# A change to a kernel

A Trainium2 kernel in Tile for eight cores. Each change is traced through the code before it is run; then its result is given, and at the end why.

## The inputs

From the reference program:

~~~python
kernel_name = 'mk_adj_preln_d2_adj_512_3d8471'
def setup_float32(seed: int = 0):
    np.random.seed(seed)
    _w = jnp.asarray
    def _rec_inputs():
        import jax
        import jax.numpy as jnp
        _gk = jax.random.key(0)
        x = -0.0003929 + 0.9999 * jax.random.normal(jax.random.fold_in(_gk, 1), (64, 256, 512), jnp.float32)
        _a = jax.random.bernoulli(jax.random.fold_in(_gk, 2), 0.0625, (256, 256))
        _a = jnp.logical_or(_a, jnp.swapaxes(_a, -1, -2))
        _a = jnp.logical_or(_a, jnp.eye(256, dtype=bool))
        _af = _a.astype(jnp.float32)
        _af = _af * jax.random.uniform(jax.random.fold_in(_gk, 3), (256, 256), jnp.float32, 0.05, 1)
        adj = _af
        return x, adj
    x, adj = _rec_inputs()
    def _L0_gnn_setup():
        import jax, jax.numpy as jnp
        import numpy as np
        B, N, D, O = (8, 4096, 512, 512)
        key = jax.random.key(0)
        k1, k2, k3, k4 = jax.random.split(key, 4)
        x = jax.random.normal(k1, (B, N, D), dtype=jnp.float32)
        adj = jax.random.uniform(k2, (N, N), dtype=jnp.float32)
        weight = jax.random.normal(k3, (D, O), dtype=jnp.float32) * 0.02
        bias = jax.random.normal(k4, (O,), dtype=jnp.float32) * 0.02
        return {'x': x, 'adj': adj, 'weight': weight, 'bias': bias}
    _L0_gnn_all = _L0_gnn_setup()
    _L0_gnn_in = {k: v for k, v in _L0_gnn_all.items() if k in ('weight', 'bias', )}
    del _L0_gnn_all
    def _L1_gnn_setup():
        import jax, jax.numpy as jnp
        import numpy as np
        B, N, D, H = (4, 2048, 512, 8)
        HD = D // H
        key = jax.random.key(0)
        ks = jax.random.split(key, 10)
        x = jax.random.normal(ks[0], (B, N, D), dtype=jnp.float32)
        adj = (jax.random.uniform(ks[1], (N, N)) < 0.1).astype(jnp.float32)
        s = 1.0 / np.sqrt(D)
        Wq = jax.random.normal(ks[2], (D, D), dtype=jnp.float32) * s
        Wk = jax.random.normal(ks[3], (D, D), dtype=jnp.float32) * s
        Wv = jax.random.normal(ks[4], (D, D), dtype=jnp.float32) * s
        Wo = jax.random.normal(ks[5], (D, D), dtype=jnp.float32) * s
        bq = jnp.zeros((D,), jnp.float32)
        bk = jnp.zeros((D,), jnp.float32)
        bv = jnp.zeros((D,), jnp.float32)
        bo = jnp.zeros((D,), jnp.float32)
        return {'x': x, 'adj': adj, 'Wq': Wq, 'bq': bq, 'Wk': Wk, 'bk': bk, 'Wv': Wv, 'bv': bv, 'Wo': Wo, 'bo': bo}
    _L1_gnn_all = _L1_gnn_setup()
    _L1_gnn_in = {k: v for k, v in _L1_gnn_all.items() if k in ('Wq', 'bq', 'Wk', 'bk', 'Wv', 'bv', 'Wo', 'bo', )}
    del _L1_gnn_all
    return {
        "x": x,
        "adj": adj,
        "L0_gnn_weight": _L0_gnn_in["weight"],
        "L0_gnn_bias": _L0_gnn_in["bias"],
        "L1_gnn_Wq": _L1_gnn_in["Wq"],
        "L1_gnn_bq": _L1_gnn_in["bq"],
        "L1_gnn_Wk": _L1_gnn_in["Wk"],
        "L1_gnn_bk": _L1_gnn_in["bk"],
        "L1_gnn_Wv": _L1_gnn_in["Wv"],
        "L1_gnn_bv": _L1_gnn_in["bv"],
        "L1_gnn_Wo": _L1_gnn_in["Wo"],
        "L1_gnn_bo": _L1_gnn_in["bo"],
    }
def setup_inputs():
    return {k: jnp.asarray(v).astype(jnp.bfloat16) for k, v in setup_float32(0).items()}
~~~

## The kernel

This version passes the check below.

~~~python
from functools import partial
from concourse import mybir
from concourse.libnrt import PhysicalAddress, get_dma_mask_from_physical, logical_to_physical_core_id
from concourse.masks import make_identity
BF = mybir.dt.bfloat16
F32 = mybir.dt.float32
ALU = mybir.AluOpType
ACTF = mybir.ActivationFunctionType
EPS = 1e-5
NB = 8
LO, HI = 1e-30, 1e30
def input_shard_spec():
    return {"x": (("core_a", "core_b", "hbm"), None, None)}
class K:
    pass
PE, ACT, DVE, POOL = "pe", "act", "dve", "pool"
LAT = {PE: 0.22, ACT: 0.17, DVE: 0.13, POOL: 0.13}
class Buf:
    def __init__(self, tag):
        self.tag, self.ops, self.tile = tag, [], None
class Op:
    def __init__(self, eng, dur, fn, deps, allocs, batch, rel, alts):
        self.eng, self.dur, self.fn, self.deps, self.allocs, self.batch, self.rel = eng, dur, fn, deps, allocs, batch, rel
        self.alts = [(eng, dur, fn)] + list(alts)
        while hasattr(fn, "func"):
            fn = fn.func
        self.kind, self.wait = fn.__name__, len(deps)
        self.succ, self.height, self.start, self.end = [], 0.0, None, None
class Graph:
    def __init__(self, depth):
        self.ops, self.depth, self.filler = [], depth, None
    def op(self, eng, dur, fn, deps=(), allocs=(), uses=(), batch=0, rel=0.0, alts=()):
        o = Op(eng, dur, fn, [d for d in deps if d], list(allocs), batch, rel, alts)
        for d in o.deps:
            d.succ.append(o)
        for a in list(allocs) + list(uses):
            a.ops.append(o)
        self.ops.append(o)
        return o
    def order(self, offset, bias):
        for o in reversed(self.ops):
            o.height = o.dur + LAT[o.eng] + max((n.height for n in o.succ), default=0.0)
        for o in self.ops:
            o.key = offset[max(o.batch, 0)] - o.height + bias.get(o.kind, 0.0)
        free = {PE: 0.0, ACT: 0.0, DVE: 0.0, POOL: 0.0}
        turns, todo, out = {}, [o for o in self.ops if not o.wait], []
        while todo:
            cand = []
            for o in todo:
                least, blocked = o.rel, False
                for a in o.allocs:
                    t = turns.setdefault(a.tag, [])
                    n = self.depth[a.tag]
                    if len(t) >= n:
                        for u in t[len(t) - n].ops:
                            if u.end is None:
                                blocked = True
                                break
                            least = max(least, u.end + LAT[u.eng])
                    if blocked:
                        break
                if blocked:
                    continue
                best = None
                for eng, dur, fn in o.alts:
                    est = max([free[eng], least] + [d.end + (LAT[d.eng] if d.eng != eng else 0.06) for d in o.deps])
                    if best is None or est + dur < best[0] + best[2] - 0.1:
                        best = (est, eng, dur, fn)
                cand.append((best, o))
            first = min(c[0][0] for c in cand)
            way, o = min((c for c in cand if c[0][0] <= first + 0.05), key=lambda c: c[1].key)
            est, o.eng, o.dur, o.fn = way
            gap = est - free[PE]
            if o.eng == PE and self.filler and gap > 0.45:
                a = Buf("pA")
                t = turns.setdefault("pA", [])
                least = max([free[PE], 0.8] + [u.end + LAT[u.eng] for u in t[-self.depth["pA"]].ops if u.end is not None] if len(t) >= self.depth["pA"] else [free[PE], 0.8])
                clear = len(t) < self.depth["pA"] or all(u.end is not None for u in t[-self.depth["pA"]].ops)
                n = int((est - 0.1 - least) / 0.14)
                if clear and n > 0:
                    f = Op(PE, n * 0.14, partial(self.filler, n), [], [a], 0, 0.0, [])
                    f.start, f.end = least, least + n * 0.14
                    a.ops.append(f)
                    t.append(a)
                    out.append(f)
                    free[PE] = f.end
                    continue
            o.start, o.end = est, est + o.dur
            free[o.eng] = o.end
            for a in o.allocs:
                turns[a.tag].append(a)
            todo.remove(o)
            for n in o.succ:
                n.wait -= 1
                if not n.wait:
                    todo.append(n)
            out.append(o)
        out.sort(key=lambda o: o.start)
        return out
def loads(tc, k, ins):
    nc = tc.nc
    c = k.const
    x = ins["x"]
    def load_x(b, eng):
        k.x[b] = k.xp.tile([128, 2, 512], BF, name="xt")
        src = x[b].rearrange("(t p) d -> p t d", p=128)
        if b == 0:
            nc.sync.dma_start(out=k.x[b][:, 0], in_=src[:, 0])
            nc.scalar.dma_start(out=k.x[b][:, 1], in_=src[:, 1])
        else:
            eng.dma_start(out=k.x[b][:], in_=src)
    def weight(key, eng):
        w = c.tile([128, 4, 512], BF, name=key)
        eng.dma_start(out=w[:], in_=ins[key].rearrange("(c p) o -> p c o", p=128))
        return w
    def rowb(key, eng):
        t = c.tile([128, 512], BF, name=key + "r")
        eng.dma_start(out=t[:], in_=ins[key].rearrange("(a d) -> a d", a=1).to_broadcast([128, 512]))
        return t
    def colb(key, eng):
        t = c.tile([128, 4], BF, name=key + "c")
        with nc.allow_non_contiguous_dma("bias columns"):
            eng.dma_start(out=t[:], in_=ins[key].rearrange("(c p) -> p c", p=128))
        return t
    load_x(0, nc.sync)
    k.adj = c.tile([128, 2, 256], BF, name="adj")
    nc.scalar.dma_start(out=k.adj[:], in_=ins["adj"].rearrange("(t p) m -> p t m", p=128))
    k.W0 = weight("L0_gnn_weight", nc.scalar)
    k.b0 = rowb("L0_gnn_bias", nc.sync)
    load_x(1, nc.sync)
    k.Wq = weight("L1_gnn_Wq", nc.sync)
    k.bq = colb("L1_gnn_bq", nc.scalar)
    k.bkr = colb("L1_gnn_bk", nc.scalar)
    k.Wk = weight("L1_gnn_Wk", nc.sync)
    k.Wv = weight("L1_gnn_Wv", nc.sync)
    load_x(2, nc.sync)
    k.bv = colb("L1_gnn_bv", nc.sync)
    k.bo = rowb("L1_gnn_bo", nc.sync)
    k.Wo = weight("L1_gnn_Wo", nc.sync)
    for b in range(3, NB):
        load_x(b, nc.sync)
def setup(tc, k, g):
    nc = tc.nc
    c = k.const
    k.ident = c.tile([128, 128], BF, name="ident")
    make_identity(nc, k.ident[:])
    k.mhalf = c.tile([128, 2], F32, name="mhalf")
    nc.gpsimd.memset(k.mhalf[:], -0.5)
    k.ones = c.tile([128, 1], F32, name="ones")
    nc.gpsimd.memset(k.ones[:], 1.0)
    k.va = []
    for i in range(3):
        va = c.tile([128, 2, 8, 65], BF, name=f"va{i}")
        nc.gpsimd.memset(va[:, :, :, 64:65], 1.0)
        k.va.append(va)
    k.mean = c.tile([128, 128], BF, name="mean")
    nc.gpsimd.memset(k.mean[:], 1.0 / 128)
    zero = c.tile([128, 256], BF, name="zero")
    nc.vector.memset(zero[:], 0.0)
    def filler(n):
        ps = k.pA.tile([128, 512], F32, name="pa")
        for _ in range(n):
            nc.tensor.matmul(ps[:, 0:256], lhsT=zero[:, 0:128], rhs=zero[:], start=True, stop=True)
    g.filler = filler
    k.rc = c.tile([128, NB, 2, 8], F32, name="rca")
    k.mask = c.tile([128, 2, 256], F32, name="mask")
    k.adjT = c.tile([128, 2, 256], BF, name="adjT")
    k.ET = c.tile([128, 2, 256], BF, name="ET")
    k.bq8 = c.tile([128, 4], F32, name="bq8")
    k.bk = c.tile([128, 4], F32, name="bkf")
    k.bob = c.tile([128, 512], F32, name="bob")
    mx = c.tile([128, 2], F32, name="mmx")
    em = c.tile([128, 2, 256], BF, name="em")
    bvb = c.tile([128, 4, 128], BF, name="bvb")
    def flip(src, buf):
        def fn():
            buf.tile = k.pT.tile([128, 4, 256], BF, name="pt")
            for t in range(2):
                for m in range(2):
                    nc.tensor.transpose(buf.tile[:, m, t * 128:(t + 1) * 128], src[:, t, m * 128:(m + 1) * 128], k.ident[:])
        return fn
    b1, b2, b3 = Buf("pT"), Buf("pT"), Buf("pA")
    o = g.op(PE, 0.4, flip(k.adj, b1), allocs=[b1], batch=-2, rel=3.2)
    k.o_adjT = g.op(DVE, 0.35, lambda: nc.vector.tensor_copy(k.adjT[:], b1.tile[:, 0:2, :]), [o], uses=[b1], batch=-2)
    def mask():
        nc.vector.tensor_scalar(k.mask[:], k.adj[:], -1.0, 1.0, op0=ALU.mult, op1=ALU.add)
        nc.vector.tensor_scalar(k.mask[:], k.mask[:], -1e9, None, op0=ALU.mult)
        nc.vector.reduce_max(mx[:], k.mask[:], axis=mybir.AxisListType.X)
        nc.vector.tensor_scalar(mx[:], mx[:], -1.0, None, op0=ALU.mult)
    def expmask():
        for t in range(2):
            nc.scalar.activation(em[:, t, :], k.mask[:, t, :], ACTF.Exp, bias=mx[:, t:t + 1])
    o = g.op(DVE, 1.9, mask, rel=7.0)
    o = g.op(ACT, 2.0, expmask, [o])
    o = g.op(PE, 0.4, flip(em, b2), [o], allocs=[b2])
    k.o_ET = g.op(DVE, 0.35, lambda: nc.vector.tensor_copy(k.ET[:], b2.tile[:, 0:2, :]), [o], uses=[b2])
    def cols():
        nc.gpsimd.tensor_scalar(k.bq8[:], k.bq[:], 0.125, None, op0=ALU.mult)
        nc.gpsimd.tensor_copy(k.bk[:], k.bkr[:])
    k.o_bqk = g.op(POOL, 0.4, cols, rel=7.0)
    o = g.op(POOL, 1.0, lambda: nc.gpsimd.tensor_copy(bvb[:], k.bv[:].unsqueeze(2).to_broadcast([128, 4, 128])), rel=12.0)
    def bob():
        b3.tile = k.pA.tile([128, 512], F32, name="pa")
        for i in range(4):
            nc.tensor.matmul(b3.tile[:], lhsT=bvb[:, i, :], rhs=k.Wo[:, i, :], start=(i == 0), stop=(i == 3))
    o = g.op(PE, 1.05, bob, [o], allocs=[b3], rel=14.5)
    k.o_bob = g.op(DVE, 0.6, lambda: nc.vector.tensor_tensor(k.bob[:], b3.tile[:], k.bo[:], op=ALU.add), [o], uses=[b3])
def batch(tc, k, g, b, cc, out):
    nc = tc.nc
    V, A, P = nc.vector, nc.scalar, nc.gpsimd
    xt = k.x[b]
    arrive = [3.5, 6.5, 11.5, 15.0][b] if b < 4 else 18.0
    def op(eng, dur, fn, deps=(), allocs=(), uses=(), rel=0.0, alts=()):
        return g.op(eng, dur, fn, deps, allocs, uses, b, rel, alts)
    def copy(eng, out, in_):
        (A.copy if eng == ACT else V.tensor_copy)(out, in_)
    def wk(tag):
        return Buf(tag)
    SH = {"hn": ([128, 2, 512], BF), "xpb": ([128, 2, 512], F32), "yT": ([128, 4, 256], BF), "x2": ([128, 2, 512], BF), "h2": ([128, 2, 512], BF), "h2T": ([128, 4, 256], BF),
          "x2b": ([128, 2, 512], F32), "qT": ([128, 4, 256], BF), "kT": ([128, 4, 256], BF), "PT": ([128, 8, 2, 256], BF), "on": ([128, 2, 512], BF), "oT": ([128, 4, 256], BF), "res": ([128, 2, 512], BF)}
    def new(buf):
        if buf.tag == "pA":
            buf.tile = k.pA.tile([128, 512], F32, name="pa")
        elif buf.tag == "pT":
            buf.tile = k.pT.tile([128, 4, 256], BF, name="pt")
        elif buf.tag == "pS":
            buf.tile = k.pS.tile([128, 2, 2, 256], F32, name="ps")
        else:
            buf.tile = k.pools[buf.tag].tile(*SH[buf.tag], name=buf.tag)
        return buf.tile
    def layernorm(which, src, dst, deps, uses, rel=0.0):
        w = {}
        def stats(t):
            def fn():
                w["st", t] = k.sm.tile([128, 6], F32, name="st")
                w["mv", t] = k.sm.tile([128, 2], F32, name="mv")
                V.bn_stats(w["st", t][:], src()[:, t, :])
                V.bn_aggr(w["mv", t][:], w["st", t][:])
            return fn
        def root(t):
            def fn():
                rs = w["rs", t] = k.sm.tile([128, 1], F32, name="rs")
                P.tensor_scalar(rs[:], w["mv", t][:, 1:2], EPS, None, op0=ALU.add)
                P.tensor_tensor(rs[:], rs[:], k.mhalf[:, 0:1], op=ALU.pow)
            return fn
        def apply(t):
            def fn():
                if t == 0:
                    new(dst)
                d = dst.tile[:, t, :]
                V.tensor_scalar(d, src()[:, t, :], w["mv", t][:, 0:1], w["rs", t][:], op0=ALU.subtract, op1=ALU.mult)
                V.tensor_scalar(d, d, 0.0, None, op0=ALU.max)
            return fn
        done = []
        for t in range(2):
            fns = [stats(t), root(t), apply(t)]
            for f, n in zip(fns, ("stats", "root", "apply")):
                f.__name__ = n + which
            o = op(DVE, 0.75, fns[0], [deps[t]], uses=uses, rel=rel)
            o = op(POOL, 0.95, fns[1], [o])
            done.append(op(DVE, 0.6, fns[2], [o] + done, allocs=[dst] if t == 0 else [], uses=uses + ([dst] if t else [])))
        return done
    hn, xpb, yT, x2, h2, h2T, x2b = (wk(n) for n in ("hn", "xpb", "yT", "x2", "h2", "h2T", "x2b"))
    o_hn = layernorm("1", lambda: xt, hn, [None, None], [], arrive)
    def f_xpb(t):
        def fn():
            if t == 0:
                new(xpb)
            P.tensor_tensor(xpb.tile[:, t, :], xt[:, t, :], k.b0[:], op=ALU.add)
        return fn
    early = b < EARLY
    if early:
        o_xpb = [None, None]
    else:
        o = op(POOL, 1.03, f_xpb(0), rel=arrive + 1, allocs=[xpb])
        o_xpb = [o, op(POOL, 1.03, f_xpb(1), [o], rel=arrive + 1, uses=[xpb])]
    o_yT = []
    for h in range(2):
        ps = Buf("pA")
        def f_adj(h=h, ps=ps):
            new(ps)
            for c2 in range(2):
                c = h * 2 + c2
                for m in range(2):
                    nc.tensor.matmul(ps.tile[:, c2 * 256:(c2 + 1) * 256], lhsT=hn.tile[:, m, c * 128:(c + 1) * 128], rhs=k.adjT[:, m, :], start=(m == 0), stop=(m == 1))
        def f_yT(eng, h=h, ps=ps):
            if h == 0:
                new(yT)
            copy(eng, yT.tile[:, 2 * h:2 * h + 2, :], ps.tile[:].rearrange("p (a b) -> p a b", a=2))
        o = op(PE, 0.53, f_adj, o_hn + [k.o_adjT], [ps], [hn])
        o_yT.append(op(ACT, 0.5, partial(f_yT, ACT), [o] + o_yT, [yT] if h == 0 else [], [ps] + ([yT] if h else []), alts=[(DVE, 0.62, partial(f_yT, DVE))]))
    o_x2, o_x2b = [], []
    for t in range(2):
        ps = Buf("pA")
        def f_lin(t=t, ps=ps):
            new(ps)
            if early:
                nc.tensor.matmul(ps.tile[:], lhsT=k.mean[:], rhs=k.b0[:], start=True, stop=False)
            for c in range(4):
                nc.tensor.matmul(ps.tile[:], lhsT=yT.tile[:, c, t * 128:(t + 1) * 128], rhs=k.W0[:, c, :], start=(c == 0 and not early), stop=(c == 3))
        def f_x2(t=t, ps=ps):
            if t == 0:
                new(x2)
            V.tensor_tensor(x2.tile[:, t, :], ps.tile[:], (xt if early else xpb.tile)[:, t, :], op=ALU.add)
        o = op(PE, 1.32 if early else 1.05, f_lin, o_yT, [ps], [yT], rel=6.5)
        o_x2.append(op(DVE, 0.6, f_x2, [o, o_xpb[t]] + o_x2, [x2] if t == 0 else [], [ps] + ([] if early else [xpb]) + ([x2] if t else [])))
    o_h2 = layernorm("2", lambda: x2.tile, h2, o_x2, [x2])
    for t in range(2):
        def f_x2b(t=t):
            if t == 0:
                new(x2b)
            P.tensor_tensor(x2b.tile[:, t, :], x2.tile[:, t, :], k.bob[:], op=ALU.add)
        o_x2b.append(op(POOL, 1.03, f_x2b, [o_x2[t], k.o_bob] + o_x2b, [x2b] if t == 0 else [], [x2] + ([x2b] if t else [])))
    def transposed(src, dst, deps):
        pt, done, prev = Buf("pT"), [], None
        for t in range(2):
            def f_tr(t=t):
                if t == 0:
                    new(pt)
                for c in range(4):
                    nc.tensor.transpose(pt.tile[:, c, t * 128:(t + 1) * 128], src.tile[:, t, c * 128:(c + 1) * 128], k.ident[:])
            def f_cp(eng, t=t):
                if t == 0:
                    new(dst)
                s = slice(t * 128, (t + 1) * 128)
                copy(eng, dst.tile[:, :, s], pt.tile[:, :, s])
            prev = op(PE, 0.29, f_tr, deps[t] + [prev], [pt] if t == 0 else [], [src] + ([pt] if t else []))
            done.append(op(DVE, 0.35, partial(f_cp, DVE), [prev] + done, [dst] if t == 0 else [], [pt] + ([dst] if t else []), alts=[(ACT, 0.5, partial(f_cp, ACT))]))
        return done
    o_h2T = transposed(h2, h2T, [[o_h2[0]], [o_h2[1]]])
    qT, kT, va = wk("qT"), wk("kT"), wk("va")
    o_q, o_k = [], []
    for ee in range(2):
        for dst, W, bias, scale, done, rel in ((qT, k.Wq, k.bq8, 0.125, o_q, 9.0), (kT, k.Wk, k.bk, 1.0, o_k, 10.5)):
            ps = Buf("pA")
            def f_qk(ee=ee, W=W, ps=ps):
                new(ps)
                for e2 in range(2):
                    e = ee * 2 + e2
                    for c in range(4):
                        nc.tensor.matmul(ps.tile[:, e2 * 256:(e2 + 1) * 256], lhsT=W[:, c, e * 128:(e + 1) * 128], rhs=h2T.tile[:, c, :], start=(c == 0), stop=(c == 3))
            def f_ev(eng, ee=ee, dst=dst, bias=bias, scale=scale, ps=ps):
                if ee == 0:
                    new(dst)
                for e2 in range(2):
                    e = ee * 2 + e2
                    src = ps.tile[:, e2 * 256:(e2 + 1) * 256]
                    if eng == ACT:
                        A.activation(dst.tile[:, e, :], src, ACTF.Identity, bias=bias[:, e:e + 1], scale=scale)
                    else:
                        V.tensor_scalar(dst.tile[:, e, :], src, scale, bias[:, e:e + 1], op0=ALU.mult, op1=ALU.add)
            o = op(PE, 1.05, f_qk, o_h2T, [ps], [h2T], rel=rel)
            done.append(op(ACT, 0.74, partial(f_ev, ACT), [o, k.o_bqk] + done, [dst] if ee == 0 else [], [ps] + ([dst] if ee else []), alts=[(DVE, 0.82, partial(f_ev, DVE))]))
    o_v = []
    for t in range(2):
        ps = Buf("pA")
        def f_v(t=t, ps=ps):
            new(ps)
            for c in range(4):
                nc.tensor.matmul(ps.tile[:], lhsT=h2T.tile[:, c, t * 128:(t + 1) * 128], rhs=k.Wv[:, c, :], start=(c == 0), stop=(c == 3))
        def f_ve(eng, t=t, ps=ps):
            copy(eng, k.va[b % 3][:, t, :, 0:64], ps.tile[:].rearrange("p (h d) -> p h d", h=8))
        o = op(PE, 1.05, f_v, o_h2T, [ps], [h2T], rel=12.0)
        o_v.append(op(ACT, 0.5, partial(f_ve, ACT), [o] + o_v, [va] if t == 0 else [], [ps] + ([va] if t else []), alts=[(DVE, 0.62, partial(f_ve, DVE))]))
    PT, on, oT, res = (wk(n) for n in ("PT", "on", "oT", "res"))
    o_P = {}
    parts = [slice(0, 128), slice(128, 256)] if b == NB - 1 else [slice(0, 256)]
    last = None
    for part in parts:
        for hp in range(4):
            ps = Buf("pS")
            n = part.stop - part.start
            def f_S(hp=hp, ps=ps, part=part, n=n):
                new(ps)
                for m in range(2):
                    for par in range(2):
                        r = slice(par * 64, par * 64 + 64)
                        nc.tensor.matmul(ps.tile[:, par, m, 0:n], lhsT=kT.tile[r, hp, m * 128:(m + 1) * 128], rhs=qT.tile[r, hp, part], start=True, stop=True)
            def f_exp(hp=hp, ps=ps, part=part, n=n, alloc=last is None):
                if alloc:
                    new(PT)
                A.activation(PT.tile[:, 2 * hp:2 * hp + 2, :, part], ps.tile[:, :, :, 0:n], ACTF.Exp)
            def f_mul(hp=hp, part=part, n=n):
                if n == 256:
                    p = PT.tile[:, 2 * hp:2 * hp + 2].rearrange("p h m q -> p h (m q)")
                    V.tensor_tensor(p, p, k.ET[:].rearrange("p m q -> p (m q)").unsqueeze(1).to_broadcast([128, 2, 512]), op=ALU.mult)
                else:
                    p = PT.tile[:, 2 * hp:2 * hp + 2, :, part]
                    V.tensor_tensor(p, p, k.ET[:, :, part].unsqueeze(1).to_broadcast([128, 2, 2, n]), op=ALU.mult)
            o = op(PE, 0.2 + 0.3 * n / 256, f_S, [o_q[hp // 2], o_k[hp // 2]], [ps], [qT, kT])
            last = op(ACT, 0.09 + 0.83 * n / 256, f_exp, [o, last], [PT] if last is None else [], [ps] + ([PT] if last else []))
            m = op(DVE, 0.08 + 0.54 * n / 256, f_mul, [last, k.o_ET], uses=[PT])
            for t in range(2):
                if part.start <= 128 * t < part.stop:
                    o_P[hp, t] = m
    rc = k.rc[:, b]
    o_on = {}
    first = None
    for t in range(2):
        for gg in range(2):
            po = Buf("pA")
            def f_AV(gg=gg, t=t, po=po):
                new(po)
                for j in range(4):
                    for m in range(2):
                        nc.tensor.matmul(po.tile[:, 65 * j:65 * j + 65], lhsT=PT.tile[:, 4 * gg + j, m, t * 128:(t + 1) * 128], rhs=k.va[b % 3][:, m, 4 * gg + j, :], start=(m == 0), stop=(m == 1))
            def f_on(gg=gg, t=t, po=po, alloc=first is None):
                if alloc:
                    new(on)
                r = rc[:, t, 4 * gg:4 * gg + 4]
                o4 = po.tile[:, 0:260].rearrange("p (h d) -> p h d", h=4)
                V.reciprocal(r, o4[:, :, 64])
                V.tensor_tensor(on.tile[:, t, 256 * gg:256 * gg + 256].rearrange("p (h d) -> p h d", h=4), o4[:, :, 0:64], r.unsqueeze(2).to_broadcast([128, 4, 64]), op=ALU.mult)
            o = op(PE, 0.3, f_AV, [o_P[2 * gg, t], o_P[2 * gg + 1, t]] + o_v, [po], [PT, va])
            o_on[t, gg] = op(DVE, 0.5, f_on, [o, first], [on] if first is None else [], [po] + ([on] if first else []))
            first = first or o_on[t, gg]
    o_oT = transposed(on, oT, [[o_on[t, 0], o_on[t, 1]] for t in range(2)])
    o_r = []
    for t in range(2):
        ps = Buf("pA")
        def f_wo(t=t, ps=ps):
            new(ps)
            for c in range(4):
                nc.tensor.matmul(ps.tile[:], lhsT=oT.tile[:, c, t * 128:(t + 1) * 128], rhs=k.Wo[:, c, :], start=(c == 0), stop=(c == 3))
        def f_res(t=t, ps=ps):
            if t == 0:
                new(res)
            V.tensor_tensor(res.tile[:, t, :], ps.tile[:], x2b.tile[:, t, :], op=ALU.add)
        o = op(PE, 1.05, f_wo, [o_oT[t]], [ps], [oT])
        o_r.append(op(DVE, 0.62, f_res, [o, o_x2b[t]] + o_r, [res] if t == 0 else [], [ps, x2b] + ([res] if t else [])))
    op(POOL, 0.6, lambda: deliver(tc, k, cc, b, res.tile, out), o_r, uses=[res])
def layernorm_relu(tc, k, src, dst):
    nc = tc.nc
    st = k.sm.tile([128, 2, 6], F32, name="st")
    mv = k.sm.tile([128, 2, 2], F32, name="mv")
    rs = k.sm.tile([128, 2], F32, name="rs")
    for t in range(2):
        nc.vector.bn_stats(st[:, t, :], src[:, t, :])
        nc.vector.bn_aggr(mv[:, t, :], st[:, t, :])
    nc.gpsimd.tensor_scalar(rs[:], mv[:, :, 1], EPS, None, op0=ALU.add)
    nc.gpsimd.tensor_tensor(rs[:], rs[:], k.mhalf[:], op=ALU.pow)
    for t in range(2):
        nc.vector.tensor_scalar(dst[:, t, :], src[:, t, :], mv[:, t, 0:1], rs[:, t:t + 1], op0=ALU.subtract, op1=ALU.mult)
    nc.vector.tensor_scalar(dst[:], dst[:], 0.0, None, op0=ALU.max)
def phase1(tc, k, b):
    nc = tc.nc
    xt = k.x[b]
    hn = k.wk.tile([128, 2, 512], BF, name="hn")
    layernorm_relu(tc, k, xt, hn)
    xpb = k.wk.tile([128, 2, 512], F32, name="xpb")
    nc.gpsimd.tensor_tensor(xpb[:], xt[:], k.b0[:].unsqueeze(1).to_broadcast([128, 2, 512]), op=ALU.add)
    yT = k.wk.tile([128, 4, 256], BF, name="yT")
    for cc in range(2):
        ps = k.pA.tile([128, 512], F32, name="pa")
        for c2 in range(2):
            c = cc * 2 + c2
            for m in range(2):
                nc.tensor.matmul(ps[:, c2 * 256:(c2 + 1) * 256], lhsT=hn[:, m, c * 128:(c + 1) * 128], rhs=k.adjT[:, m, :], start=(m == 0), stop=(m == 1))
        nc.scalar.copy(yT[:, 2 * cc:2 * cc + 2, :], ps[:].rearrange("p (a b) -> p a b", a=2))
    x2 = k.wk.tile([128, 2, 512], BF, name="x2")
    for t in range(2):
        ps = k.pA.tile([128, 512], F32, name="pa")
        for c in range(4):
            nc.tensor.matmul(ps[:], lhsT=yT[:, c, t * 128:(t + 1) * 128], rhs=k.W0[:, c, :], start=(c == 0), stop=(c == 3))
        nc.vector.tensor_tensor(x2[:, t, :], ps[:], xpb[:, t, :], op=ALU.add)
    h2 = k.wk.tile([128, 2, 512], BF, name="h2")
    layernorm_relu(tc, k, x2, h2)
    k.x2b[b] = k.wk.tile([128, 2, 512], F32, name="x2b")
    nc.gpsimd.tensor_tensor(k.x2b[b][:], x2[:], k.bob[:].unsqueeze(1).to_broadcast([128, 2, 512]), op=ALU.add)
    h2T = k.wk.tile([128, 4, 256], BF, name="h2T")
    pt = k.pT.tile([128, 4, 256], BF, name="pt")
    for t in range(2):
        for c in range(4):
            nc.tensor.transpose(pt[:, c, t * 128:(t + 1) * 128], h2[:, t, c * 128:(c + 1) * 128], k.ident[:])
    nc.scalar.copy(h2T[:], pt[:])
    qT = k.wk.tile([128, 4, 256], BF, name="qT")
    kT = k.wk.tile([128, 4, 256], BF, name="kT")
    for dst, W, bias, scale in ((qT, k.Wq, k.bq8, 0.125), (kT, k.Wk, k.bk, 1.0)):
        for ee in range(2):
            ps = k.pA.tile([128, 512], F32, name="pa")
            for e2 in range(2):
                e = ee * 2 + e2
                for c in range(4):
                    nc.tensor.matmul(ps[:, e2 * 256:(e2 + 1) * 256], lhsT=W[:, c, e * 128:(e + 1) * 128], rhs=h2T[:, c, :], start=(c == 0), stop=(c == 3))
            for e2 in range(2):
                e = ee * 2 + e2
                nc.scalar.activation(dst[:, e, :], ps[:, e2 * 256:(e2 + 1) * 256], ACTF.Identity, bias=bias[:, e:e + 1], scale=scale)
    va = k.va[b % 2]
    for t in range(2):
        ps = k.pA.tile([128, 512], F32, name="pa")
        for c in range(4):
            nc.tensor.matmul(ps[:], lhsT=h2T[:, c, t * 128:(t + 1) * 128], rhs=k.Wv[:, c, :], start=(c == 0), stop=(c == 3))
        nc.scalar.copy(va[:, t, :, 0:64], ps[:].rearrange("p (h d) -> p h d", h=8))
    k.qT[b], k.kT[b] = qT, kT
def probs_safe(tc, k, b, PT):
    nc = tc.nc
    qT, kT = k.qT[b], k.kT[b]
    for t in range(2):
        for g in range(2):
            ps = k.pS.tile([128, 2, 2, 256], F32, name="ps")
            for j in range(2):
                for par in range(2):
                    r = slice(par * 64, par * 64 + 64)
                    nc.tensor.matmul(ps[:, par, j, :], lhsT=qT[r, 2 * g + j, t * 128:(t + 1) * 128], rhs=kT[r, 2 * g + j, :], start=True, stop=True)
            mx = k.sm.tile([128, 4], F32, name="mx")
            nm = k.sm.tile([128, 4], F32, name="nm")
            sc = k.wk.tile([128, 4, 256], F32, name="sc")
            P = k.wk.tile([128, 4, 256], BF, name="P")
            for h in range(4):
                nc.vector.tensor_tensor_reduce(out=sc[:, h, :], in0=ps[:, h % 2, h // 2, :], in1=k.mask[:, t, :], scale=1.0, scalar=-3.0e38, op0=ALU.add, op1=ALU.max, accum_out=mx[:, h:h + 1])
            nc.vector.tensor_scalar(nm[:], mx[:], -1.0, None, op0=ALU.mult)
            for h in range(4):
                nc.scalar.activation(P[:, h, :], sc[:, h, :], ACTF.Exp, bias=nm[:, h:h + 1])
            pt = k.pT.tile([128, 4, 2, 128], BF, name="pt")
            for h in range(4):
                for m in range(2):
                    nc.tensor.transpose(pt[:, h, m, :], P[:, h, m * 128:(m + 1) * 128], k.ident[:])
            nc.vector.tensor_copy(PT[:, 4 * g:4 * g + 4, :, t * 128:(t + 1) * 128], pt[:])
def phase2(tc, k, b):
    nc = tc.nc
    PT = k.wk.tile([128, 8, 2, 256], BF, name="PT")
    probs_safe(tc, k, b, PT)
    va = k.va[b % 2]
    on = k.wk.tile([128, 2, 512], BF, name="on")
    rc = k.sm.tile([128, 2, 8], F32, name="rc")
    for t in range(2):
        for g in range(2):
            pa = k.pA.tile([128, 512], F32, name="pa")
            po = pa[:, 0:260].rearrange("p (h d) -> p h d", h=4)
            for j in range(4):
                for m in range(2):
                    nc.tensor.matmul(po[:, j, :], lhsT=PT[:, 4 * g + j, m, t * 128:(t + 1) * 128], rhs=va[:, m, 4 * g + j, :], start=(m == 0), stop=(m == 1))
            r = rc[:, t, 4 * g:4 * g + 4]
            nc.vector.reciprocal(r, po[:, :, 64])
            nc.vector.tensor_tensor(on[:, t, 256 * g:256 * g + 256].rearrange("p (h d) -> p h d", h=4), po[:, :, 0:64], r.unsqueeze(2).to_broadcast([128, 4, 64]), op=ALU.mult)
    oT = k.wk.tile([128, 4, 256], BF, name="oT")
    pt = k.pT.tile([128, 4, 256], BF, name="pt")
    for t in range(2):
        for c in range(4):
            nc.tensor.transpose(pt[:, c, t * 128:(t + 1) * 128], on[:, t, c * 128:(c + 1) * 128], k.ident[:])
    nc.scalar.copy(oT[:], pt[:])
    res = k.rp.tile([128, 2, 512], BF, name="res")
    for t in range(2):
        ps = k.pA.tile([128, 512], F32, name="pa")
        for c in range(4):
            nc.tensor.matmul(ps[:], lhsT=oT[:, c, t * 128:(t + 1) * 128], rhs=k.Wo[:, c, :], start=(c == 0), stop=(c == 3))
        nc.vector.tensor_tensor(res[:, t, :], ps[:], k.x2b[b][:, t, :], op=ALU.add)
    return res
def place(arm):
    rank = arm.logical % 8
    base = arm.logical - rank
    root = PhysicalAddress.from_phys(logical_to_physical_core_id(base))
    return rank, base, root, lambda r: get_dma_mask_from_physical(logical_to_physical_core_id(base + r), root.phys)
def guard(tc, k, cc):
    nc = tc.nc
    rc = k.rc[:].rearrange("p b t h -> p (b t h)")
    ok = k.const.tile([128, NB * 16], F32, name="ok")
    mn = k.const.tile([128, 1], F32, name="mn")
    nc.vector.tensor_scalar(ok[:], rc, HI, None, op0=ALU.is_le)
    nc.vector.scalar_tensor_tensor(ok[:], rc, LO, ok[:], op0=ALU.is_ge, op1=ALU.mult)
    nc.vector.tensor_reduce(mn[:], ok[:], op=ALU.min, axis=mybir.AxisListType.X)
    flag = k.const.tile([128, 1], F32, name="flag")
    nc.vector.tensor_copy(flag[:], mn[:])
    cc.remote_dma_broadcast_einops(k.flags[:], flag[:], remote_sem=cc.sems[NB + 1], repeat="R p f -> S p R f")
    cc.wait_inc(cc.sems[NB + 1], 16, acquire=[k.flags[:]])
    al = k.const.tile([128, 1], F32, name="al")
    nc.vector.tensor_reduce(al[:], k.flags[:].rearrange("p r f -> p (r f)"), op=ALU.min, axis=mybir.AxisListType.X)
    ps = k.pA.tile([128, 512], F32, name="pa")
    nc.tensor.matmul(ps[0:1, 0:1], lhsT=al[:], rhs=k.ones[:], start=True, stop=True)
    cnt = k.const.tile([1, 1], mybir.dt.int32, name="cnt")
    nc.vector.tensor_copy(cnt[:], ps[0:1, 0:1])
    return nc.values_load(cnt[0:1, 0:1], min_val=0, max_val=128)
def redo(tc, k, cc, out):
    nc = tc.nc
    E = mybir.EngineType
    for b in range(NB):
        phase1(tc, k, b)
        res = phase2(tc, k, b)
        for arm in tc.SwitchCoreId([E.Pool, E.SP], n=128):
            rank, base, root, mask = place(arm)
            if rank == 0:
                nc.sync.dma_start(out=out[b].rearrange("(t p) d -> p t d", p=128), in_=res[:])
            else:
                cc.remote_dma(k.again[rank - 1, b].rearrange("(t p) d -> p t d", p=128), res[:], remote_sem=cc.sems[NB + 2], pid=root.pnc, routing_id=root.rid, dma_engine_mask=mask(rank))
    for arm in tc.SwitchCoreId([E.Pool, E.SP], n=128):
        rank, base, root, mask = place(arm)
        if rank == 0:
            cc.wait_inc(cc.sems[NB + 2], NB * sum(mask(r).bit_count() for r in range(1, 8)), acquire=[k.again[:]])
            nc.sync.dma_start(
                out=out[NB:8 * NB].rearrange("(r b) n d -> r (b n d)", b=NB).rearrange("r (p e) -> p r e", p=128),
                in_=k.again[:].rearrange("r b n d -> r (b n d)").rearrange("r (p e) -> p r e", p=128))
def deliver(tc, k, cc, b, res, out):
    nc = tc.nc
    E = mybir.EngineType
    parts = [(b, slice(0, 2))] if b < NB - 1 else [(b, slice(0, 1)), (b + 1, slice(1, 2))]
    for arm in tc.SwitchCoreId([E.Pool, E.SP, E.Activation] if b == NB - 1 else [E.Pool, E.SP], n=128):
        rank, base, root, mask = place(arm)
        inc = sum(mask(r).bit_count() for r in range(1, 8))
        if rank == 0 and b == 0:
            cc.wait_entry_barrier(synchronizes=[k.slots[0][:]])
        for sem, T in parts:
            rows = slice(T.start * 128, T.stop * 128)
            if rank == 0:
                (nc.sync if b < NB - 1 else nc.scalar).dma_start(out=out[b, rows].rearrange("(t p) d -> p t d", p=128), in_=res[:, T])
                cc.wait_inc(cc.sems[sem], inc, acquire=[k.slots[sem][:]])
                nc.sync.dma_start(
                    out=out.rearrange("(r b) n d -> b r n d", b=NB)[b, 1:8, rows].rearrange("r n d -> r (n d)").rearrange("r (p e) -> p r e", p=128),
                    in_=k.slots[sem].rearrange("r n d -> r (n d)").rearrange("r (p e) -> p r e", p=128))
            else:
                cc.remote_dma(k.slots[sem][rank - 1].rearrange("(t p) d -> p t d", p=128), res[:, T], remote_sem=cc.sems[sem], pid=root.pnc, routing_id=root.rid, dma_engine_mask=mask(rank))
EARLY = 2
BIAS = {'<lambda>': 4.95, 'f_cp': 11.57, 'f_x2b': -12.81, 'stats2': -5.84, 'f_yT': 13.09, 'f_qk': 2.01, 'expmask': -4.39, 'fn': 2.55, 'root2': -2.2, 'f_on': -10.59, 'f_wo': 3.91, 'mask': -4.11, 'f_x2': 7.73, 'f_exp': -4.82, 'root1': 2.08, 'f_S': -8.97, 'f_ev': 15.63, 'f_tr': -2.59, 'apply1': -1.99, 'f_ve': 6.61, 'f_v': 5.58, 'f_res': 4.02, 'f_lin': 13.67, 'f_adj': -0.81, 'cols': -7.25, 'apply2': -2.04, 'f_mul': 1.86, 'f_AV': 4.19, 'bob': 3.58, 'stats1': -1.42}
OFFSET = [0, 9.34, 20.2, 27.44, 42.53, 74.53, 81.04, 91.19]
DEPTH = {"hn": 3, "xpb": 3, "yT": 2, "x2": 2, "h2": 2, "h2T": 2, "x2b": 3, "qT": 2, "kT": 2, "PT": 2, "on": 2, "oT": 2, "res": 3, "va": 3, "pA": 5, "pT": 1, "pS": 1}
def kernel(tc, ins, outs):
    nc = tc.nc
    out = outs[0]
    k = K()
    k.x, k.x2b, k.qT, k.kT = {}, {}, {}, {}
    from contextlib import ExitStack
    with ExitStack() as es:
        k.const = es.enter_context(tc.tile_pool(name="const", bufs=1))
        k.xp = es.enter_context(tc.tile_pool(name="xp", bufs=NB))
        k.sm = es.enter_context(tc.tile_pool(name="sm", bufs=6))
        k.wk = es.enter_context(tc.tile_pool(name="wk", bufs=2))
        k.rp = es.enter_context(tc.tile_pool(name="rp", bufs=3))
        k.pools = {n: (k.rp if d == 3 else k.wk) for n, d in DEPTH.items()}
        for n in ("pA", "pT", "pS"):
            setattr(k, n, es.enter_context(tc.psum_pool(name=n, bufs=DEPTH[n])))
        k.slots = [nc.dram_tensor(f"slots{b}", [7, 256 if b < NB - 1 else 128, 512], BF) for b in range(NB + 1)]
        k.again = nc.dram_tensor("again", [7, NB, 256, 512], BF)
        k.flags = k.const.tile([128, 8, 1], F32, name="flags")
        with tc.collective(replica_groups=[list(range(8))], shared_outs=[s[:] for s in k.slots] + [k.again[:], k.flags[:]], sems=NB + 3) as cc:
            g = Graph(DEPTH)
            with tc.manual_schedule():
                loads(tc, k, ins)
                setup(tc, k, g)
                for b in range(NB):
                    batch(tc, k, g, b, cc, out)
                for o in g.order(OFFSET, BIAS):
                    o.fn()
            good = guard(tc, k, cc)
            with tc.If(good < 128):
                redo(tc, k, cc, out)
~~~

## The check

Each version is built for the chip and then run in the instruction-level simulator with its race detector on. The run must end, and the outputs must be finite and agree with the reference within bounds. A version can fail by a data race, a semaphore race, a deadlock, NaN or inf, wrong values, a read of memory that it has not written, or a refusal by the build. The simulator fills memory that was never written with NaN and refuses most reads of bytes that still belong to an earlier tile. Tile gives a tile its slot at its first write; tiles of one tag take their slots in the order in which the code first writes them, while other ready work may be reordered; a deadlock over slots is found when the kernel is built.

## Change 1, to the kernel above

~~~diff
--- before.py
+++ after.py
@@ -181,19 +181,25 @@
         return fn
     b1, b2, b3 = Buf("pT"), Buf("pT"), Buf("pA")
     o = g.op(PE, 0.4, flip(k.adj, b1), allocs=[b1], batch=-2, rel=3.2)
-    k.o_adjT = g.op(DVE, 0.35, lambda: nc.vector.tensor_copy(k.adjT[:], b1.tile[:, 0:2, :]), [o], uses=[b1], batch=-2)
+    def f_adjT(eng):
+        (nc.scalar.copy if eng == ACT else nc.vector.tensor_copy)(k.adjT[:], b1.tile[:, 0:2, :])
+    k.o_adjT = g.op(DVE, 0.35, partial(f_adjT, DVE), [o], uses=[b1], batch=-2, alts=[(ACT, 0.5, partial(f_adjT, ACT))])
     def mask():
-        nc.vector.tensor_scalar(k.mask[:], k.adj[:], -1.0, 1.0, op0=ALU.mult, op1=ALU.add)
-        nc.vector.tensor_scalar(k.mask[:], k.mask[:], -1e9, None, op0=ALU.mult)
+        nc.scalar.activation(k.mask[:], k.adj[:], ACTF.Identity, bias=k.ones[:], scale=-1.0)
+        nc.scalar.activation(k.mask[:], k.mask[:], ACTF.Copy, scale=-1e9)
+    def maskmax():
         nc.vector.reduce_max(mx[:], k.mask[:], axis=mybir.AxisListType.X)
         nc.vector.tensor_scalar(mx[:], mx[:], -1.0, None, op0=ALU.mult)
     def expmask():
         for t in range(2):
             nc.scalar.activation(em[:, t, :], k.mask[:, t, :], ACTF.Exp, bias=mx[:, t:t + 1])
-    o = g.op(DVE, 1.9, mask, rel=7.0)
-    o = g.op(ACT, 2.0, expmask, [o])
-    o = g.op(PE, 0.4, flip(em, b2), [o], allocs=[b2])
-    k.o_ET = g.op(DVE, 0.35, lambda: nc.vector.tensor_copy(k.ET[:], b2.tile[:, 0:2, :]), [o], uses=[b2])
+    def f_ET(eng):
+        (nc.scalar.copy if eng == ACT else nc.vector.tensor_copy)(k.ET[:], b2.tile[:, 0:2, :])
+    o = g.op(ACT, 1.2, mask, rel=3.4)
+    o = g.op(DVE, 0.8, maskmax, [o])
+    o = g.op(ACT, 1.0, expmask, [o])
+    o = g.op(PE, 0.3, flip(em, b2), [o], allocs=[b2])
+    k.o_ET = g.op(DVE, 0.35, partial(f_ET, DVE), [o], uses=[b2], alts=[(ACT, 0.5, partial(f_ET, ACT))])
     def cols():
         nc.gpsimd.tensor_scalar(k.bq8[:], k.bq[:], 0.125, None, op0=ALU.mult)
         nc.gpsimd.tensor_copy(k.bk[:], k.bkr[:])
@@ -230,6 +236,7 @@
         return buf.tile
     def layernorm(which, src, dst, deps, uses, rel=0.0):
         w = {}
+        either = b < EITHER
         def stats(t):
             def fn():
                 w["st", t] = k.sm.tile([128, 6], F32, name="st")
@@ -242,23 +249,29 @@
                 rs = w["rs", t] = k.sm.tile([128, 1], F32, name="rs")
                 P.tensor_scalar(rs[:], w["mv", t][:, 1:2], EPS, None, op0=ALU.add)
                 P.tensor_tensor(rs[:], rs[:], k.mhalf[:, 0:1], op=ALU.pow)
+                if either:
+                    nb = w["nb", t] = k.sm.tile([128, 1], F32, name="nb")
+                    P.tensor_scalar(nb[:], w["mv", t][:, 0:1], rs[:], -1.0, op0=ALU.mult, op1=ALU.mult)
             return fn
-        def apply(t):
+        def apply(t, eng):
             def fn():
                 if t == 0:
                     new(dst)
                 d = dst.tile[:, t, :]
+                if eng == ACT:
+                    A.activation(d, src()[:, t, :], ACTF.Relu, bias=w["nb", t][:], scale=w["rs", t][:])
+                    return
                 V.tensor_scalar(d, src()[:, t, :], w["mv", t][:, 0:1], w["rs", t][:], op0=ALU.subtract, op1=ALU.mult)
                 V.tensor_scalar(d, d, 0.0, None, op0=ALU.max)
             return fn
         done = []
         for t in range(2):
-            fns = [stats(t), root(t), apply(t)]
+            fns = [stats(t), root(t), apply(t, DVE)]
             for f, n in zip(fns, ("stats", "root", "apply")):
                 f.__name__ = n + which
             o = op(DVE, 0.75, fns[0], [deps[t]], uses=uses, rel=rel)
-            o = op(POOL, 0.95, fns[1], [o])
-            done.append(op(DVE, 0.6, fns[2], [o] + done, allocs=[dst] if t == 0 else [], uses=uses + ([dst] if t else [])))
+            o = op(POOL, 1.2 if either else 0.95, fns[1], [o])
+            done.append(op(DVE, 0.6, fns[2], [o] + done, allocs=[dst] if t == 0 else [], uses=uses + ([dst] if t else []), alts=[(ACT, 0.75, apply(t, ACT))] if either else []))
         return done
     hn, xpb, yT, x2, h2, h2T, x2b = (wk(n) for n in ("hn", "xpb", "yT", "x2", "h2", "h2T", "x2b"))
     o_hn = layernorm("1", lambda: xt, hn, [None, None], [], arrive)
@@ -387,7 +400,7 @@
                 else:
                     p = PT.tile[:, 2 * hp:2 * hp + 2, :, part]
                     V.tensor_tensor(p, p, k.ET[:, :, part].unsqueeze(1).to_broadcast([128, 2, 2, n]), op=ALU.mult)
-            o = op(PE, 0.2 + 0.3 * n / 256, f_S, [o_q[hp // 2], o_k[hp // 2]], [ps], [qT, kT])
+            o = op(PE, 0.16 + 0.27 * n / 256, f_S, [o_q[hp // 2], o_k[hp // 2]], [ps], [qT, kT])
             last = op(ACT, 0.09 + 0.83 * n / 256, f_exp, [o, last], [PT] if last is None else [], [ps] + ([PT] if last else []))
             m = op(DVE, 0.08 + 0.54 * n / 256, f_mul, [last, k.o_ET], uses=[PT])
             for t in range(2):
@@ -411,7 +424,7 @@
                 o4 = po.tile[:, 0:260].rearrange("p (h d) -> p h d", h=4)
                 V.reciprocal(r, o4[:, :, 64])
                 V.tensor_tensor(on.tile[:, t, 256 * gg:256 * gg + 256].rearrange("p (h d) -> p h d", h=4), o4[:, :, 0:64], r.unsqueeze(2).to_broadcast([128, 4, 64]), op=ALU.mult)
-            o = op(PE, 0.3, f_AV, [o_P[2 * gg, t], o_P[2 * gg + 1, t]] + o_v, [po], [PT, va])
+            o = op(PE, 0.26, f_AV, [o_P[2 * gg, t], o_P[2 * gg + 1, t]] + o_v, [po], [PT, va])
             o_on[t, gg] = op(DVE, 0.5, f_on, [o, first], [on] if first is None else [], [po] + ([on] if first else []))
             first = first or o_on[t, gg]
     o_oT = transposed(on, oT, [[o_on[t, 0], o_on[t, 1]] for t in range(2)])
@@ -609,8 +622,9 @@
             else:
                 cc.remote_dma(k.slots[sem][rank - 1].rearrange("(t p) d -> p t d", p=128), res[:, T], remote_sem=cc.sems[sem], pid=root.pnc, routing_id=root.rid, dma_engine_mask=mask(rank))
 EARLY = 2
-BIAS = {'<lambda>': 4.95, 'f_cp': 11.57, 'f_x2b': -12.81, 'stats2': -5.84, 'f_yT': 13.09, 'f_qk': 2.01, 'expmask': -4.39, 'fn': 2.55, 'root2': -2.2, 'f_on': -10.59, 'f_wo': 3.91, 'mask': -4.11, 'f_x2': 7.73, 'f_exp': -4.82, 'root1': 2.08, 'f_S': -8.97, 'f_ev': 15.63, 'f_tr': -2.59, 'apply1': -1.99, 'f_ve': 6.61, 'f_v': 5.58, 'f_res': 4.02, 'f_lin': 13.67, 'f_adj': -0.81, 'cols': -7.25, 'apply2': -2.04, 'f_mul': 1.86, 'f_AV': 4.19, 'bob': 3.58, 'stats1': -1.42}
-OFFSET = [0, 9.34, 20.2, 27.44, 42.53, 74.53, 81.04, 91.19]
+EITHER = 3
+BIAS = {}
+OFFSET = [8.0 * b for b in range(NB)]
 DEPTH = {"hn": 3, "xpb": 3, "yT": 2, "x2": 2, "h2": 2, "h2T": 2, "x2b": 3, "qT": 2, "kT": 2, "PT": 2, "on": 2, "oT": 2, "res": 3, "va": 3, "pA": 5, "pT": 1, "pS": 1}
 def kernel(tc, ins, outs):
     nc = tc.nc
@@ -621,7 +635,7 @@
     with ExitStack() as es:
         k.const = es.enter_context(tc.tile_pool(name="const", bufs=1))
         k.xp = es.enter_context(tc.tile_pool(name="xp", bufs=NB))
-        k.sm = es.enter_context(tc.tile_pool(name="sm", bufs=6))
+        k.sm = es.enter_context(tc.tile_pool(name="sm", bufs=20))
         k.wk = es.enter_context(tc.tile_pool(name="wk", bufs=2))
         k.rp = es.enter_context(tc.tile_pool(name="rp", bufs=3))
         k.pools = {n: (k.rp if d == 3 else k.wk) for n, d in DEPTH.items()}
~~~

### Trace

1. The hunks in the diff's order.
 - `f_adjT` and `f_ET` give the evacuations of `b1` and `b2` (tag pT) an ACT alternative into `k.adjT` and `k.ET`.
 - `mask` moves to ACT; `maskmax` keeps the max and negation on DVE.
 - `root` gains `nb`, a new tag in `k.sm`; `apply` gains an ACT form for b < 3.
 - f_S and f_AV durations shrink.
 - `EITHER = 3`, `BIAS = {}`, `OFFSET = [8.0 * b ...]`.
 - `k.sm` goes from 6 to 20 buffers.

2. Is the ACT mask the same function? `activation(k.mask, k.adj, Identity, bias=k.ones[:], scale=-1.0)` gives 1 - adj. The Trainium skill's ScalarE page defines ACTIVATE as func(scale * in + bias) in fp32, with scale and bias immediate or [128,1] pointers. adj is bf16, zero or at least about 0.05, so 1 - adj is exact. The Copy then multiplies by -1e9 in place, element for element, into F32. Entries are still 0 down to -1e9.

3. Does the sharp softmax survive? `maskmax` reduces [128,2,256] to mx [128,2] and negates it. `expmask` computes exp(mask - max); the maximal entry gives exactly exp(0) = 1, and ties remain ties because equal inputs round equally. The row sum stays at least 1, so no empty row appears. `redo` reads the same `k.mask` with the same meaning.

4. Who writes the new operands first? `k.ones` is memset on Pool inside `setup`, emitted before any graph op. `k.adj` comes from the DMA in `loads`. rel=3.4 is only a planning time; if the data comes later, Tile's semaphores hold the ACT instruction. The dependency chain is mask (ACT), maskmax (DVE), expmask (ACT), flip (PE), f_ET, each listed as a dep of the next.

5. Are the closures sound? `f_adjT` reads `b1.tile` when run, after flip has set it. `Op` unwraps `partial` through `func`, so `__name__` exists. In `order`, `est, o.eng, o.dur, o.fn = way` picks exactly one alternative, so each evacuation is emitted once. ACT may read bf16 PSUM and write SBUF, so both copies are legal.

6. Is `nb` right? `P.tensor_scalar(nb, mv[:,0:1], rs, -1.0, mult, mult)` is mean * rs * -1, all operands SBUF F32 [128,1], after rs got its pow on the same Pool queue. Could Pool's unsynchronised cores expose stale rs? Each core works on its own 16 partitions, and Tile tracks the dependency besides. Relu(rs * x - mean * rs) equals max((x - mean) * rs, 0), to rounding. The ACT form writes all of `d`, and its inputs `nb` and `rs` come from `root`, a dep of apply. Batches 3 to 7 never take the ACT alternative, so the missing `w["nb", t]` there is never looked up.

7. Can `hn` or `h2` be first written out of order now that two engines apply? t=1 depends on t=0 through `done`, so its start is later and `new(dst)` runs first. For two batches, start times may invert by at most about the 0.05 window. Slot release adds at least 0.13 after the last user's end, so that user still has an earlier start and is emitted first.

8. `sm` tiles are not in `DEPTH`, so can the planner run past their slots? mv and rs are allocated twice per layernorm: 8 * 2 * 2 = 32 each. The risk is stats1 running early while its apply waits for hn (depth 3). Trip b=0: released almost at once. Trip b=4: between its first mv and its apply1, the others allocated are at most stats1 of batches 5 to 7 (6), stats2 of batches 0 to 3 (8) and its own second one, 15 in all. Trip b=7: stats2 of the seven earlier batches (14) plus one. All are below 20, provided earlier batches lead, which equal heights and rising offsets favour. st frees after bn_aggr. nb has only 3 * 2 * 2 = 12 allocations. With 6 slots this could have locked; with 20 it does not.

9. Space: slots at 32-byte granularity make sm per slot st 64, mv 32, rs 32, nb 32, mx 32, nm 32, rc 64 = 288 bytes, times 20 = 5760. Constants are about 40 KB, xp 16 KB, wk 82 KB, rp 37 KB. The total is near 181 KB, well under the roughly 208 KiB the SBUF page gives. PSUM: pA 5 banks, pT 1, pS 2, unchanged at 8.

10. With BIAS empty, can `order` find no candidate, so that `min` fails or slots lock? All buffers in `DEPTH` are checked before picking. One kind of lock has five pA held by later batches while an earlier one needs pA. One shape: f_lin of batches 5, 5, 6, 6, 7 waiting on x2, held by 3 and 4, whose f_x2b waits on x2b from batch 0's f_res. Batches 4 onward arrive at 18.0, and their f_lin needs two apply1 ops and two stats each on DVE. DVE carries roughly 14 us per batch, and the key 8b - height puts batch 5's f_lin (about 40 - 20) behind all of batch 0 (at most about 0). DVE does not reach it while batch 0 has ready work.

11. A second shape: four f_qk and one f_v of batch b+2 holding pA, with f_S(b) stuck behind PT and f_AV(b-2). That needs f_AV to lag four batches; its key is about 32 lower in offset than the f_qk, so it is picked first. And bob: rel 14.5, offset 0 with a long tail, so it takes the next pA before batches 3 and later build up. No cycle is found, though the full list cannot be rolled out by hand.

12. Emission is by start time, and every dep starts before its successor, so the per-engine in-order queues follow one linear order. Fillers start in a PE gap at or after `free[PE]`, so pA order stays that of PE.

13. Deliver: rank 0's entry barrier sits in `b == 0`; does batch 0 deliver first? All batches share one shape, and batch 0 leads by arrival and 8 in key; its f_res precedes batch 1's. Batch 7 comes last by the same reasoning, so its ACT arm blocks no remaining exp. Semaphore counts are untouched: one index per batch, plus `b + 1` for the half.

14. va: `f_ve` of b+3 allocates "va" at depth 3, so it is emitted after f_AV of b. Batch 3 reuses va0 after batch 0's AVs. The duration edits in f_S and f_AV only shift the plan.

15. Weighing: operands and arithmetic close. The riskiest new access is the ACT apply reading `nb` and `rs`; `o = op(POOL, 1.2 if either else 0.95, fns[1], [o])` as its dep closes it. What remains is a slot lock from the new order, judged unlikely because sm rose to 20. The forecast is a pass.

Verdict before the run: it passes the check (chance of passing: 83 in 100).

### Result

The version passed the check.

## Why change 1 passed

A near version deadlocked:

~~~text
concourse.bass_interp.DeadlockException: Deadlock detected!
Tile mv_558 (needed by I-560, InstBNStatsAggregate from kernel.py::245) is waiting for a slot of tag 'mv' (without tag= or offset=, a tile's tag is its name) of pool 'sm' (bufs=6); all of that tag's slots are held by mv_466, mv_481, mv_502, mv_519, mv_535, mv_547.
If the tiles on a line above must be live at the same time, raise bufs= for their tag or give some of them another tag.
Core 0, ins I-572, InstTensorScalarPtr from kernel.py::264 deadlocked waiting for instruction I-560, InstBNStatsAggregate from kernel.py::245 to start in instruction I-572
[cut]
~~~

From that version to this one:

~~~diff
--- before.py
+++ after.py
@@ -636,5 +636,5 @@
         k.const = es.enter_context(tc.tile_pool(name="const", bufs=1))
         k.xp = es.enter_context(tc.tile_pool(name="xp", bufs=NB))
-        k.sm = es.enter_context(tc.tile_pool(name="sm", bufs=6))
+        k.sm = es.enter_context(tc.tile_pool(name="sm", bufs=20))
         k.wk = es.enter_context(tc.tile_pool(name="wk", bufs=2))
         k.rp = es.enter_context(tc.tile_pool(name="rp", bufs=3))
~~~

The place most likely to break is the `sm` slot count under the new schedule. `stats` first writes an `mv` tile, and that slot is free only after its last read: in `apply` for the DVE form, in `root` for the ACT form, which takes `nb` instead. `BIAS = {}` and `OFFSET = [8.0 * b for b in range(NB)]`, with the changed durations and engine alternatives, choose a new order. `Graph.order` checks slots only for the tags in `DEPTH`, so it ignores `mv`.

The near version differs in one line, `bufs=6`, and shows the result. I-560, a `V.bn_aggr`, needs a seventh `mv` while six tiles hold every slot. I-572, an `apply` (`V.tensor_scalar` on `src()`), waits for I-560 to start. Both are DVE instructions in emission order, so this `apply` cannot run before the `bn_aggr` that waits for a slot; the printed lines do not say which held tile it would release.

With `bufs=20`, the trace's trips for b=4 and b=7 count 15 other tiles each, so 16 slots with the waiting tile itself. An `apply2` that waits also stays below: `x2` depth 2 admits one later batch's two `stats2`, beside at most 14 `stats1` and its own second tile, 17 others and so 18 slots. These counts assume that earlier batches lead.

The rule, that a full tag blocks its next first write, is in the message. The earlier kernel had `bufs=6` too, but its own order fitted.

On a chip. No chip run of this version is shown, and a pass in the simulator leaves that open.

The trace in hindsight. The forecast was right. Step 8 decided it: it names the right tag family and says six slots could lock, as the near version's run shows.

Step 13 is false in "All batches share one shape": `early = b < EARLY` drops `f_xpb` for batches 0 and 1, `either` lengthens `root` for batches 0 to 2, and batch 7 splits `parts` in two. Step 8's "equal heights" leans on the same idea.

Step 8 tested only `stats1` waiting for `hn`, leaving `apply2` waiting for `h2` uncounted. Its 32 and 15 recount correctly, though 15 leaves out the waiting tile itself; so do step 9's 288 and 5760.

Step 7's limit of about 0.05 is too small. When another op takes its DVE turn, an `apply` may switch to ACT with a start up to about 0.25 earlier, from the durations 0.6 and 0.75 and the 0.1 margin in `order`. The step's argument from slot release does not need that limit.

Steps 10 and 11 rested on estimated keys rather than a rolled-out order; the pass settles those slot doubts for this schedule only.

To carry over. When a change alters a hand-made emission order, count the live tiles of every pool tag that the planner does not model, from first write to last access, against `bufs`. An order that fitted six slots says nothing about the next order.
